# A change to a kernel

A Trainium2 kernel in raw Bass. Each change is traced through the code before it is run; then its result is given, and at the end why.

## The inputs

From the reference program:

~~~python
kernel_name = 'mk_seq_preln_d2_jaxref_r8_c53f82'
~~~

The reference program's inputs, by name, type and shape:

~~~text
L0_attn_x: float32 [2, 1024, 256]
L0_attn_Wq: float32 [256, 256]
L0_attn_Wk: float32 [256, 256]
L0_attn_Wv: float32 [256, 256]
L0_attn_Wo: float32 [256, 256]
L0_ffn_weight: float32 [256, 256]
L0_ffn_gamma: float32 [256]
L0_ffn_beta: float32 [256]
L0_ffn_ln_weight: float32 [256]
L0_ffn_ln_bias: float32 [256]
L1_attn_W_Q: float32 [16, 256, 128]
L1_attn_W_K: float32 [16, 256, 128]
L1_attn_W_V: float32 [16, 256, 128]
L1_attn_W_O: float32 [16, 128, 256]
L1_attn_b_Q: float32 [16, 128]
L1_attn_b_K: float32 [16, 128]
L1_attn_b_V: float32 [16, 128]
L1_attn_b_O: float32 [256]
L1_ffn_gate_weight: float32 [64, 256]
L1_ffn_Wg: float32 [64, 176, 256]
L1_ffn_Wu: float32 [64, 176, 256]
L1_ffn_Wd: float32 [64, 256, 176]
L1_ffn_Sg: float32 [352, 256]
L1_ffn_Su: float32 [352, 256]
L1_ffn_Sd: float32 [256, 352]
~~~

## The kernel

This version passes the check below. Parts that the changes do not touch are left out, as marked.

~~~python
from contextlib import ExitStack
import numpy as np
import concourse.bass as bass
from concourse import mybir
F32 = mybir.dt.float32
F16 = mybir.dt.float16
BF16 = mybir.dt.bfloat16
U32 = mybir.dt.uint32
ALU = mybir.AluOpType
ACT = mybir.ActivationFunctionType
AX = mybir.AxisListType
ds = bass.ds
P = 128
B, S, D = 2, 1024, 256
T = B * S
NT = T // P
BT = S // P
DC = D // P
# ... lines 19 to 23 left out
E, M, C = 64, 176, 96
MH = M // 2
K, NG, TG = 6, 8, 3
# ... lines 27 to 31 left out
OOB = 65536
ZD = 24
def constants():
# ... lines 35 to 42 left out
    before = (np.arange(P)[:, None] < np.arange(P)[None, :]).astype(np.float32)
    iota = np.broadcast_to(np.arange(C, dtype=np.float32), (P, C))
    token = np.arange(T, dtype=np.float32).reshape(NT, P).T
    last = np.where(np.arange(P) == C - 1, OOB, -T).astype(np.float32)[:, None]
# ... lines 47 to 51 left out
def build(nc, t_in, out):
    g = Prog()
    with ExitStack() as ctx:
        def sb(name, shape, dt=F32, c=ctx):
            return c.enter_context(nc.sbuf_tensor(name, shape, dt))
        made = {}
        def sem(name):
            if name not in made:
                made[name] = ctx.enter_context(nc.semaphore(name))
            return made[name]
        g.sb, g.sem, g.t = sb, sem, t_in
        g.bank = [ctx.enter_context(nc.psum_tensor(f"bank{i}", [P, 2, 512], F32)) for i in range(4)]
        g.x = sb("x", [P, NT, D])
        g.identf = sb("identf", [P, P])
# ... lines 66 to 73 left out
        g.lrows = nc.dram_tensor("last_rows", (E, D), F32, kind="Internal").ap()
# ... lines 75 to 98 left out
def load(nc, g):
    s_x, s_c, s_v = g.sem("ld_x"), g.sem("ld_const"), g.sem("ld_cast")
    with ExitStack() as c:
        maskf = g.sb("maskf", [P, P], F32, c)
        with nc.Block() as block:
            @block.sync
            def _(sp):
                sp.dma_start(g.identf[:, :], g.t["c_ident"]).then_inc(s_c, 16)
                sp.dma_start(maskf[:, :], g.t["c_mask"]).then_inc(s_c, 16)
                sp.dma_start(g.x[:, :, :], g.t["x"].rearrange("b (n p) d -> p (b n) d", p=P)).then_inc(s_x, 16)
            @block.gpsimd
            def _(pool):
                pool.memset(g.zero[:, :], 0.0)
            @block.vector
            def _(dve):
                dve.wait_ge(s_c, 32)
                dve.tensor_copy(g.identh[:, :], g.identf[:, :]).then_inc(s_v, 1)
                dve.tensor_copy(g.identb[:, :], g.identf[:, :]).then_inc(s_v, 1)
                dve.tensor_copy(g.maskb[:, :], maskf[:, :]).then_inc(s_v, 1)
                dve.wait_ge(s_x, 16)
                dve.wait_ge(s_v, 3)
def norm(nc, g, tag, kind, loads=None, pool_work=None):
    s_sq, s_ch = [g.sem(f"{tag}_{n}") for n in ("sqrt", "chain")]
    s_st, s_ag, s_xn, s_tr = [g.sem(f"n_{n}") for n in ("stats", "aggr", "xn", "tr")]
# ... lines 123 to 126 left out
    with ExitStack() as c:
# ... lines 128 to 135 left out
        with nc.Block() as block:
            def evac(eng, p):
                eng.wait_ge(s_tr, N0 // 2 + p + 1)
                for c_ in range(DC):
# ... lines 140 to 147 left out
                    elif kind == "ffn":
                        ins = eng.activation(dst, src, ACT.Identity, bias=g.lnb[:, c_:c_ + 1],
                                             scale=g.lnw[:, c_:c_ + 1])
# ... lines 151 to 154 left out
            def _(dve):
# ... lines 156 to 161 left out
                if tag == "n0":
                    for t in range(NT):
                        dve.bn_stats(st[:, t, :], g.x[:, t, :]).then_inc(s_st, 1)
                for t in range(NT):
                    if tag == "n0":
                        dve.wait_ge(s_st, N0 + t + 1)
# ... lines 168 to 188 left out
                for t in range(NT):
                    dve.tensor_scalar(xn[:, t, :], g.x[:, t, :], g.mean[:, t:t + 1], g.rstd[:, t:t + 1],
                                      ALU.subtract, ALU.mult).then_inc(s_xn, 1)
# ... lines 192 to 203 left out
            def _(act):
                for lv in range(levels):
                    act.wait_ge(s_ch, 3 if lv == 0 else 11)
                    act.activation(sq[:, :], ve, ACT.Sqrt).then_inc(s_sq, 1)
                if kind == "split":
                    for p in range(NT // 2):
                        act.wait_ge(s_tr, N0 // 2 + p + 1)
                        for c_ in range(DC):
                            act.activation(g.xs[0][:, c_, p * 256:(p + 1) * 256],
                                           g.bank[p % 2][:, 0, c_ * 256:(c_ + 1) * 256], ACT.Copy).then_inc(s_hi, 1)
                else:
                    for p in range(0, NT // 2, 2):
                        evac(act, p)
            @block.tensor
            def _(pe):
                for p in range(NT // 2):
                    pe.wait_ge(s_xn, N0 + 2 * p + 2)
                    if p >= 2:
                        pe.wait_ge(s_ev[p % 2], N0 // 4 + p // 2)
                    for c_ in range(DC):
                        for j in range(2):
                            ins = pe.transpose(g.bank[p % 2][:, 0, (2 * c_ + j) * P:(2 * c_ + j + 1) * P],
                                               xn[:, 2 * p + j, c_ * P:(c_ + 1) * P], g.identf[:, :])
                    ins.then_inc(s_tr, 1)
            @block.gpsimd
            def _(pool):
                if pool_work:
                    pool_work(pool)
            @block.sync
            def _(sp):
                if loads:
                    loads(sp)
                if kind == "keep":
                    xv = g.xrows.rearrange("(n p) d -> p n d", p=P)
                    for q in range(4):
                        sp.wait_ge(s_xn, N0 + 4 * q + 4)
                        sp.dma_start(xv[:, 4 * q:4 * q + 4, :], xn[:, 4 * q:4 * q + 4, :]).then_inc(s_kept, 16)
                    sp.wait_ge(s_kept, 64)
# ... lines 242 to 246 left out
def ffn_weights(g, c):
    s_in, s_scale, s_ab, s_all, s_sg = [g.sem(f"fw_{n}") for n in ("in", "scale", "absmax", "all", "sign")]
# ... lines 249 to 265 left out
    def scaled(dve):
        dve.wait_ge(s_all, 1)
        dve.tensor_scalar(gam[:, :], gam[:, :], am[:, 1:2], None, ALU.mult).then_inc(s_scale, 1)
# ... lines 269 to 287 left out
def l0_qkv(nc, g, sign, absmax, all_reduce, scaled):
    w, rope = g.w0, g.rope
    s_mm, s_sw = g.sem("q0_mm"), g.sem("q0_scaled")
    s_rot, s_v, s_add, s_hi, s_lo = [g.sem(f"q0_{n}") for n in ("rot", "v", "add", "hi", "lo")]
    with ExitStack() as c:
        rot = [g.sb(f"rot{i}", [P, 2, 2 * D], F32, c) for i in range(2)]
        with nc.Block() as block:
            @block.tensor
            def _(pe):
                pe.wait_ge(s_sw, 1)
                for t in range(NT):
                    if t >= 2:
                        pe.wait_ge(s_rot, t - 1)
                        pe.wait_ge(s_v, t - 1)
                    for half in range(2):
                        cols = slice(0, 512) if half == 0 else slice(512, 768)
                        for c_ in range(DC):
                            ins = pe.matmul(g.bank[2 * half + t % 2][:, 0, 0:cols.stop - cols.start],
                                            g.xT[:, c_, t * P:(t + 1) * P], w[:, c_, cols],
                                            start=(c_ == 0), stop=(c_ == DC - 1))
                    ins.then_inc(s_mm, 1)
            @block.vector
            def _(dve):
                absmax(dve)
                dve.tensor_scalar(w[:, :, D:2 * D], w[:, :, D:2 * D], float(DH0) ** -0.5, None,
                                  ALU.mult).then_inc(s_sw, 1)
# ... lines 314 to 322 left out
                for t in range(NT):
                    dve.wait_ge(s_mm, t + 1)
                    ps = g.bank[t % 2][:, 0, :]
# ... lines 326 to 343 left out
            def _(pool):
                all_reduce(pool)
                for t in range(NT):
                    pool.wait_ge(s_rot, t + 1)
                    r = rot[t % 2]
                    pool.tensor_tensor(r[:, 0, :], r[:, 0, :], r[:, 1, :], ALU.add).then_inc(s_add, 1)
            @block.scalar
            def _(act):
                sign(act)
                for t in range(NT):
                    act.wait_ge(s_mm, t + 1)
                    hs = slice(t // BT * H, (t // BT + 1) * H)
                    act.activation(g.v0[:, hs, t % BT, :], g.bank[2 + t % 2][:, 0, 0:D].rearrange(
                        "p (h d) -> p h d", d=DH0), ACT.Copy).then_inc(s_v, 1)
                    act.wait_ge(s_add, t + 1)
                    r = rot[t % 2][:, 0, :].rearrange("p (q h d) -> p q h d", q=2, h=H)
                    for q in range(2):
                        ins = act.activation(g.qk[:, hs, t % BT, q, 0:DH0], r[:, q], ACT.Copy)
                    ins.then_inc(s_hi, 1)
def l0_attention(nc, g, w_begin, w_split, w_load, w_store):
# ... lines 364 to 383 left out
    with ExitStack() as c:
# ... lines 385 to 407 left out
        with nc.Block() as block:
# ... lines 409 to 481 left out
            def max_scores(pe, t, m, s):
# ... lines 483 to 487 left out
                ps = s1_place(t)
                keys = kT[s].rearrange("p t d -> p (t d)")
                for c4 in range(-(-(i + 1) // 4)):
                    w_ = min(4, i + 1 - 4 * c4) * P
                    diag = c4 == i // 4
# ... lines 493 to 563 left out
            def _(act):
                def zt_copy(q):
                    act.wait_ge(pv_ready, q + 2)
                    act.activation(zts[:, :], zT, ACT.Copy).then_inc(zt_out, 1)
                def pair(which, p, n0, s0):
                    for h in range(2):
                        n, s = n0 + h, s0 + h
                        for k in range(BT):
                            act.wait_ge(st_ready, n * BT + (k + 1))
                            if which != "first" and h == 0 and k == 0:
                                act.wait_ge(pv_ready, p)
                            kb = ORDER[k]
                            act.activation(pT[s][:, off[kb]:off[kb + 1]], ST[k % 2][:, 0:(BT - kb) * P],
                                           ACT.Exp).then_inc(e_ready, 1)
                            if which != "first" and h * BT + k == ZT_STEP:
                                zt_copy(p - 1)
                all_pairs(act, pair)
                zt_copy(NP - 1)
# ... lines 582 to 618 left out
def l1_weights(g, c):
# ... lines 620 to 622 left out
    parts = [g.sb(f"pw_part{i}", [P, 2, DC * 3 * P], F16, c) for i in range(2)]
    scale = g.sb("pw_scale", [P, 1], F32, c)
# ... lines 625 to 630 left out
    def begin(pool):
        pool.memset(scale[:, :], float(DH1) ** -0.5).then_inc(s_set, 1)
        pool.wait_ge(s_set, 1)
    def split(pool, q):
        n, at = width(q), done(q)
        pool.wait_ge(s_in[q % 2], 16 * (q // 2 + 1))
        if q < H:
            wq = w[q % 2].rearrange("p (c n) -> p c n", c=DC)[:, :, 0:P]
            pool.tensor_tensor(wq, wq, scale[:, :].unsqueeze(2).to_broadcast([P, DC, P]), ALU.mult).then_inc(s_split, 1)
# ... lines 640 to 643 left out
        pool.tensor_copy(parts[q % 2][:, 0, 0:n], w[q % 2][:, 0:n]).then_inc(s_split, 1)
        pool.wait_ge(s_split, at + 1)
        pool.tensor_tensor(parts[q % 2][:, 1, 0:n], w[q % 2][:, 0:n], parts[q % 2][:, 0, 0:n],
                           ALU.subtract).then_inc(s_split, 1)
    def load(sp, q):
        if q >= 2:
            sp.wait_ge(s_split, done(q - 1))
        src = g.t["wqkv1"][q].rearrange("p c n -> p (c n)") if q < H else \
            g.t["wo1"][:, 2 * (q - H):2 * (q - H) + 2, :].rearrange("p h n -> p (h n)")
        sp.dma_start(w[q % 2][:, 0:width(q)], src).then_inc(s_in[q % 2], 16)
    def store(sp, q):
        sp.wait_ge(s_split, done(q + 1))
        out = g.w1h[q] if q < H else g.wo1h[:, :, (q - H) * 2 * D:(q - H + 1) * 2 * D].rearrange("a p n -> p a n")
        sp.dma_start(out, parts[q % 2][:, :, 0:width(q)]).then_inc(g.s_parts[q % 2], 16)
    return begin, split, load, store
LAG = 5
PSCALE = 32768.0
NCH = 6
def l1_fetch(g, eng, n, par, first):
    sem = g.sem("a1_w_first") if first else g.sem(f"a1_w{par}")
# ... lines 664 to 666 left out
def l1_attention(nc, g, b):
    PREP = {0: 0, 1: 1, 3: 2, 4: 3, 6: 4, 7: 5}
    NBUF = 4
# ... lines 670 to 678 left out
    def all_heads(eng, head):
# ... lines 680 to 683 left out
        head(eng, N0 + H - 1, 1, "last")
    def steps(which):
        return range(BT + (LAG + 1 if which == "last" else 0))
# ... lines 687 to 690 left out
    with ExitStack() as c:
        probs = [g.sb(f"a1{b}_p{i}", [P, max(blocks[i::NBUF]) * P], F32, c) for i in range(NBUF)]
        parts = [g.sb(f"a1{b}_ph{i}", [P, 2 * max(blocks[i::NBUF]) * P], F16, c) for i in range(NBUF)]
# ... lines 694 to 727 left out
        def prep_hi(act, k, par, n):
# ... lines 729 to 734 left out
            else:
                act.activation(prep_dst(k, par, 0), G_ps[k % 2], ACT.Copy).then_inc(g_hi, 1)
        def prep_lo(dve, k, par, n):
            dve.wait_ge(g_hi, n * NCH + (k + 1))
            if k < 4:
                ins = dve.scalar_tensor_tensor(prep_dst(k, par, 1), G_ps[k % 2], g.bias[par][:, k // 2:k // 2 + 1],
                                               prep_dst(k, par, 0), ALU.add, ALU.subtract)
# ... lines 742 to 744 left out
        def prep_due(which, j):
            if j > BT - 1 and which == "last":
# ... lines 747 to 749 left out
            return None if which == "last" or j - 1 not in PREP else (PREP[j - 1], False)
# ... lines 751 to 756 left out
        with nc.Block() as block:
            @block.sync
            def _(sp):
                for n in range(N0, N0 + H):
                    for j in range(BT):
                        w_ = 2 * blocks[j] * P
                        sp.wait_ge(p_lo, n * BT + (j + 1))
                        if n * BT + j >= NBUF:
                            sp.wait_ge(v_done, n * BT + (j + 1 - NBUF))
                        sp.dma_start_transpose(turned[j % NBUF][:, 0:2 * blocks[j], :],
                                               parts[j % NBUF][:, 0:w_]).then_inc(pt_in[j % NBUF], 16)
            @block.gpsimd
            def _(pool):
                def next_weights(n, par):
# ... lines 771 to 774 left out
                    pool.tensor_tensor(g.bias[par][:, :], g.bqk[:, ds(hb, 1), :].rearrange("p o q -> p (o q)"),
                                       g.bscale[:, :], ALU.mult).then_inc(b_ready, 1)
                    l1_fetch(g, pool, hb, par, False)
                def head(eng, n, par, which, more):
                    for j in range(BT):
# ... lines 780 to 782 left out
                        eng.tensor_tensor(rinv[:, par, j:j + 1], rinv[:, par, j:j + 1], g.pscale[:, :],
                                          ALU.mult).then_inc(r_ready, 1)
# ... lines 785 to 789 left out
                for par in range(2):
                    head(pool, N0 + H - 2 + par, par, "last", b + 1 < B)
            @block.tensor
            def _(pe):
# ... lines 794 to 801 left out
                def scores(eng, n, par, at_start, j):
# ... lines 803 to 808 left out
                    ps = S_ps[j % 4]
                    for c4 in range(-(-nb // 4)):
                        w_ = min(4, nb - 4 * c4) * P
                        diag = c4 == i // 4
                        for a, k_ in PARTS:
                            ins = eng.matmul(ps[:, c4 * 512:c4 * 512 + w_], qT[par][a][:, i * P:(i + 1) * P],
                                             kT[par][k_][:, c4 * 512:c4 * 512 + w_],
                                             start=(a, k_) == PARTS[0],
                                             stop=(a, k_) == PARTS[-1] and not diag)
                        if diag:
                            ins = eng.matmul(ps[:, i * P:(i + 1) * P], g.identb[:, :], g.maskb[:, :],
# ... lines 820 to 837 left out
                def head(eng, n, par, which):
                    for j in steps(which):
                        if j + 1 < BT:
                            scores(eng, n, par, which == "first" and b == 0, j + 1)
                        elif j + 1 == BT and which != "last":
                            scores(eng, n + 1, 1 - par, False, 0)
                        if j in PREP and which != "last":
# ... lines 845 to 857 left out
            def _(act):
                for k in range(NCH):
                    prep_hi(act, k, 0, N0)
                def head(eng, n, par, which):
                    for j in steps(which):
                        if (e := earlier(which, j, LAG + 1)) is not None and e[0] in (3, 7):
# ... lines 864 to 866 left out
                            eng.activation(z_dst(nn, jj // 4, 0), z_src, ACT.Copy,
                                           scale=1.0 / PSCALE).then_inc(z_hi, 1)
# ... lines 869 to 879 left out
                        if (e := earlier(which, j, 1)) is not None:
# ... lines 881 to 886 left out
                            eng.activation(parts[slot][:, 0:w_], probs[slot][:, 0:w_], ACT.Copy,
                                           scale=rinv[:, p_, jj:jj + 1]).then_inc(p_hi, 1)
                all_heads(act, head)
            @block.vector
            def _(dve):
# ... lines 892 to 898 left out
                def head(eng, n, par, which):
                    for j in steps(which):
# ... lines 901 to 905 left out
                        if (e := earlier(which, j, LAG + 1)) is not None and e[0] in (3, 7):
# ... lines 907 to 910 left out
                            eng.scalar_tensor_tensor(z_dst(nn, half, 1), z_src, 1.0 / PSCALE,
                                                     z_dst(nn, half, 0), ALU.mult,
# ... lines 913 to 915 left out
                        elif j + 1 == BT and which != "last":
# ... lines 917 to 920 left out
                        if (e := earlier(which, j, 2)) is not None:
# ... lines 922 to 925 left out
                            eng.scalar_tensor_tensor(parts[slot][:, w_:2 * w_], probs[slot][:, 0:w_],
                                                     rinv[:, p_, jj:jj + 1], parts[slot][:, 0:w_],
                                                     ALU.mult, ALU.subtract).then_inc(p_lo, 1)
                all_heads(dve, head)
def proj_out1(nc, g, b):
    PARTS = [(0, 0), (0, 1), (1, 0)]
    s_mm, s_add, s_bo, s_bv, s_c = [g.sem(f"o1_{n}") for n in ("mm", "add", "bo", "bv_part", "const")]
    N0 = b * BT
    with nc.Block() as block:
        @block.tensor
        def _(pe):
            if b == 0:
                pe.wait_ge(s_bv, 2)
                for h in range(H):
                    for a, w_ in PARTS:
                        ins = pe.matmul(g.bank[0][:, 0, 0:D], g.bvp[:, a, h:h + 1].to_broadcast([P, P]),
                                        g.wo1p[w_][:, h, :], start=(h == 0 and (a, w_) == PARTS[0]),
                                        stop=(h == H - 1 and (a, w_) == PARTS[-1]))
                ins.then_inc(s_bv, 1)
            for n in range(BT):
                if n >= 2:
                    pe.wait_ge(s_add, N0 + n - 1)
                for h in range(H):
                    for a, w_ in PARTS:
                        ins = pe.matmul(g.bank[2 + n % 2][:, 0, 0:D], g.z[a][:, h, n * P:(n + 1) * P],
                                        g.wo1p[w_][:, h, :], start=(h == 0 and (a, w_) == PARTS[0]),
                                        stop=(h == H - 1 and (a, w_) == PARTS[-1]))
                ins.then_inc(s_mm, 1)
        @block.vector
        def _(dve):
            if b == 0:
                dve.tensor_copy(g.bvp[:, 0, :], g.bv[:, :]).then_inc(s_bv, 1)
                dve.wait_ge(s_bv, 1)
                dve.tensor_tensor(g.bvp[:, 1, :], g.bv[:, :], g.bvp[:, 0, :], ALU.subtract).then_inc(s_bv, 1)
                dve.wait_ge(s_bv, 3)
                dve.tensor_tensor(g.bo[:, :], g.bank[0][:, 0, 0:D], g.bo[:, :], ALU.add).then_inc(s_c, 1)
            for n in range(BT):
                t = b * BT + n
                dve.wait_ge(s_mm, N0 + n + 1)
                dve.wait_ge(s_bo, N0 + n + 1)
                dve.tensor_tensor(g.x[:, t, :], g.bank[2 + n % 2][:, 0, 0:D], g.x[:, t, :],
                                  ALU.add).then_inc(s_add, 1)
                if n:
                    dve.wait_ge(s_add, N0 + n)
                    dve.bn_stats(g.stats[:, t - 1, :], g.x[:, t - 1, :])
            dve.wait_ge(s_add, N0 + BT)
            dve.bn_stats(g.stats[:, b * BT + BT - 1, :], g.x[:, b * BT + BT - 1, :])
        @block.gpsimd
        def _(pool):
            pool.wait_ge(s_c, 1)
            for n in range(BT):
                pool.tensor_tensor(g.x[:, b * BT + n, :], g.x[:, b * BT + n, :], g.bo[:, :],
                                   ALU.add).then_inc(s_bo, 1)
def proj_out0(nc, g):
    s_t, s_c, s_mm, s_add, s_z = [g.sem(f"o0_{n}") for n in ("turn", "copy", "mm", "add", "z")]
    with ExitStack() as c:
        g.z = g.sb("z0", [P, NT, D], F32, c)
        zT = [g.sb(f"o0_zT{i}", [P, DC, P], F32, c) for i in range(2)]
        with nc.Block() as block:
            @block.tensor
            def _(pe):
                def out(n):
# ... lines 988 to 993 left out
                    ins.then_inc(s_mm, 1)
                for n in range(NT):
# ... lines 996 to 998 left out
                    for k in range(DC):
                        ins = pe.transpose(g.bank[n % 2][:, 0, k * P:(k + 1) * P],
                                           g.z[:, n, k * P:(k + 1) * P], g.identf[:, :])
# ... lines 1002 to 1006 left out
            def _(dve):
                def add(n):
                    dve.wait_ge(s_mm, n + 1)
                    dve.tensor_tensor(g.x[:, n, :], g.bank[2 + n % 2][:, 0, 0:D], g.x[:, n, :],
                                      ALU.add).then_inc(s_add, 1)
# ... lines 1012 to 1014 left out
                for n in range(NT):
                    dve.wait_ge(s_t, n + 1)
                    if n >= 2:
                        dve.wait_ge(s_mm, n - 1)
                    dve.tensor_copy(zT[n % 2][:, :, :], g.bank[n % 2][:, 0, 0:DC * P].rearrange(
                        "p (k q) -> p k q", k=DC)).then_inc(s_c, 1)
                    if n:
                        add(n - 1)
                    if n >= 2:
                        row_stats(n - 2)
                add(NT - 1)
# ... lines 1026 to 1028 left out
            def _(act):
                for t in range(NT):
                    b0 = t // BT
                    src = g.zl[:, b0 * H:(b0 + 1) * H, (t % BT) * DH0:(t % BT + 1) * DH0]
                    act.activation(g.z[:, t, :].rearrange("p (h d) -> p h d", d=DH0), src,
                                   ACT.Copy).then_inc(s_z, 1)
def l0_ffn(nc, g):
    s_mm, s_bt, s_add = [g.sem(f"f0_{n}") for n in ("mm", "beta", "add")]
    with nc.Block() as block:
        @block.tensor
        def _(pe):
            for t in range(NT):
                if t >= 4:
                    pe.wait_ge(s_add, t - 3)
                for c_ in range(DC):
                    ins = pe.matmul(g.bank[t % 4][:, 0, 0:D], g.xT[:, c_, t * P:(t + 1) * P], g.wf[:, c_, :],
                                    start=(c_ == 0), stop=(c_ == DC - 1))
                ins.then_inc(s_mm, 1)
        @block.gpsimd
        def _(pool):
            for t in range(NT):
                pool.tensor_tensor(g.x[:, t, :], g.x[:, t, :], g.beta[:, :], ALU.add).then_inc(s_bt, 1)
        @block.vector
        def _(dve):
            for t in range(NT):
                dve.wait_ge(s_mm, t + 1)
                dve.wait_ge(s_bt, t + 1)
                dve.tensor_tensor(g.x[:, t, :], g.bank[t % 4][:, 0, 0:D], g.x[:, t, :], ALU.add).then_inc(s_add, 1)
                if t:
                    dve.wait_ge(s_add, t)
                    dve.bn_stats(g.stats[:, t - 1, :], g.x[:, t - 1, :])
            dve.wait_ge(s_add, NT)
            dve.bn_stats(g.stats[:, NT - 1, :], g.x[:, NT - 1, :])
def l1_buffers(nc, g, c2):
    g.wsplit = [g.sb(f"wsplit{i}", [P, 2, DC, 3 * P], F16, c2) for i in range(2)]
    g.xs = [g.sb(f"x_part{a}", [P, DC, T], F16, c2) for a in range(2)]
    g.vs = [[g.sb(f"v_part{i}{a}", [P, BT, P], F16, c2) for a in range(2)] for i in range(2)]
    g.z = [g.sb(f"z1_part{a}", [P, H, S], F16, c2) for a in range(2)]
    g.wo1p = [g.sb(f"wo1_part{a}", [P, H, D], F16, c2) for a in range(2)]
    g.bqk = g.sb("bqk1", [P, H, 2], F32, c2)
    g.bv = g.sb("bv1", [P, H], F32, c2)
    g.bias = [g.sb(f"bias{i}", [P, 2], F32, c2) for i in range(2)]
    g.bscale = g.sb("bscale", [P, 2], F32, c2)
    g.pscale = g.sb("p_scale", [P, 1], F32, c2)
    g.bo = g.sb("bo1", [P, D], F32, c2)
    g.bvp = g.sb("bv_part", [P, 2, H], F16, c2)
# ... lines 1075 to 1084 left out
    def scales(pool):
        pool.memset(g.bscale[:, 0:1], float(DH1) ** -0.5).then_inc(s_set, 1)
        pool.memset(g.bscale[:, 1:2], 1.0).then_inc(s_set, 1)
        pool.memset(g.pscale[:, :], PSCALE).then_inc(s_set, 1)
        pool.wait_ge(s_set, 3)
        pool.wait_ge(s_in, 48)
        for n in range(2):
            pool.tensor_tensor(g.bias[n][:, :], g.bqk[:, n, :], g.bscale[:, :], ALU.mult).then_inc(b_ready, 1)
    return loads, scales
# ... lines 1094 to 1099 stand in the diff
        g.wk = g.sb("wk", [P, NT, 8], F32, c)
        g.src = g.sb("src", [C, E], U32, c)
        g.dst = g.sb("dst", [C, E], U32, c)
        g.wovT = g.sb("wovT", [E, T], F32, c)
        with ExitStack() as c1:
            g.xn = g.sb("xn", [P, NT, D], F32, c)
            norm(nc, g, "n3", "keep")
        with ExitStack() as c2:
            g.wgu = [g.sb(f"wgu{i}", [P, DC, 2 * M], F32, c2) for i in range(XP)]
# ... lines 1109 to 1117 stand in the diff
    sd = g.sb("sd", [P, NMS, D], F32, c)
    before = g.sb("before", [P, P], F32, c)
    beforeb = g.sb("beforeb", [P, P], BF16, c)
    onesb = g.sb("onesb", [P, P], BF16, c)
    iota = g.sb("iota", [P, C], F32, c)
    token = g.sb("token", [P, NT], F32, c)
    last = g.sb("last", [P, 1], F32, c)
    ph = [g.sb(f"at_slot{i}", [P, NT, C], F16, c) for i in range(2)]
    eh = [g.sb(f"at_expert{i}", [P, NT, 2, E], F16, c) for i in range(2)]
# ... lines 1127 to 1131 left out
    oh = g.sb("onehot", [P, K, NT, E], BF16, c)
# ... lines 1133 to 1141 left out
    v = g.sb("v", [P, K, NT], F32, c)
# ... lines 1143 to 1146 left out
    s_gu, s_sil, s_h, s_dn, s_add = [g.sem(f"r_{n}") for n in ("gu", "silu", "h", "down", "add")]
# ... lines 1148 to 1150 left out
    g.s_wgu = [g.sem(f"x_wgu{i}") for i in range(XB // 2)]
# ... lines 1152 to 1158 left out
    with nc.Block() as block:
        @block.sync
        def _(sp):
            for dst, name in ((gate, "gate"), ):
                sp.dma_start(dst[:, :, :], g.t[name].rearrange("(c p) n -> p c n", p=P)).then_inc(s_in, 16)
            sp.dma_start(before[:, :], g.t["c_before"]).then_inc(s_in, 16)
            sp.dma_start(iota[:, :], g.t["c_iota"]).then_inc(s_in, 16)
            sp.dma_start(token[:, :], g.t["c_token"]).then_inc(s_in, 16)
            sp.dma_start(last[:, :], g.t["c_last"]).then_inc(s_in, 16)
            sp.dma_start(sgu[:, :, :], g.t["sgu"]).then_inc(s_w, 16)
            for i, (m, w_) in enumerate(SM):
                sp.dma_start(sd[0:w_, i, :], g.t["sd"][m:m + w_, :]).then_inc(s_w, 16)
            for e in range(XP):
                sp.dma_start(g.wgu[e][:, :, :], g.t["wgu"][e]).then_inc(g.s_wgu[e // 2], 16)
                sp.dma_start(g.wd[e][:, :, :], g.t["wd"][e]).then_inc(g.s_wgu[e // 2], 16)
        gu_steps = [(q, m) for q in range(NQ) for m in range(NMS)]
        @block.tensor
        def _(pe):
# ... lines 1177 to 1217 left out
            for q in range(NQ):
                if q >= 2:
                    pe.wait_ge(s_we, q - 1)
                for j in range(4):
                    ins = pe.transpose(g.bank[2 + q % 2][0:E, 1, j * P:(j + 1) * P], msc[:, 4 * q + j, :],
                                       g.identf[:, :])
                ins.then_inc(s_wt, 1)
            for k in range(K):
# ... lines 1226 to 1231 left out
                for t in range(NT):
                    ins = pe.matmul(g.bank[0][0:C, 1, 0:2 * E], ph[k % 2][:, t, :],
                                    eh[k % 2][:, t, :, :].rearrange("p a e -> p (a e)"),
                                    start=(k == 0 and t == 0), stop=(k == K - 1 and t == NT - 1))
                ins.then_inc(s_used, 1)
            for t in range(2 * K + 2, NT):
                shared_down(t)
        @block.scalar
        def _(act):
            act.wait_ge(s_ex, 1)
            act.activation(sc[:, :, :], tmp[:, :, :], ACT.Exp).then_inc(s_ex, 1)
            for n in range(len(gu_steps)):
                act.wait_ge(s_gu, n + 1)
                if n >= 2:
                    act.wait_ge(s_h, n - 1)
                w_ = SM[gu_steps[n][1]][1]
                act.activation(sg[n % 2][0:w_, :], g.bank[2][0:w_, n % 2, :], ACT.Silu).then_inc(s_sil, 1)
            for q in range(NQ):
                act.wait_ge(s_wt, q + 1)
                act.activation(g.wovT[:, q * 512:(q + 1) * 512], g.bank[2 + q % 2][0:E, 1, :],
                               ACT.Copy).then_inc(s_we, 1)
        @block.vector
        def _(dve):
# ... lines 1255 to 1260 left out
            def shared_sum(t):
                dve.wait_ge(s_dn, t + 1)
                dve.tensor_tensor(g.x[:, t, :], down_bank(t), g.x[:, t, :], ALU.add).then_inc(s_add, 1)
            done = 0
            def shared(upto):
                nonlocal done
                while done < upto:
# ... lines 1268 to 1270 left out
                    dve.tensor_tensor(hT[0:w_, m, q * 512:(q + 1) * 512], g.bank[3][0:w_, done % 2, :],
                                      sg[done % 2][0:w_, :], ALU.mult).then_inc(s_h, 1)
# ... lines 1273 to 1283 left out
            chained(dve.tensor_reduce(rs, sc[:, :, :], AX.X, ALU.add))
            chained(dve.reciprocal(rs, rs))
            chained(dve.tensor_tensor(sc[:, :, :], sc[:, :, :], rs.unsqueeze(2).to_broadcast([P, NT, E]), ALU.mult))
# ... lines 1287 to 1296 left out
            for k in range(TG):
                chained(dve.tensor_tensor(gmask[:, min(k, 1)], gid, gif[:, :, k:k + 1].to_broadcast([P, NT, NG]),
                                          ALU.is_equal))
                if k:
                    chained(dve.tensor_tensor(gmask[:, 0], gmask[:, 0], gmask[:, 1], ALU.add))
            chained(dve.tensor_tensor(msc.rearrange("p t (a b) -> p (t a) b", b=GS),
                                      sc.rearrange("p t (a b) -> p (t a) b", b=GS),
                                      gmask[:, 0].rearrange("p t a -> p (t a)").unsqueeze(2).to_broadcast(
                                          [P, NT * NG, GS]), ALU.mult))
            shared(4)
            for t in range(NT):
                ins = dve.max(g.wk[:, t, :], msc[:, t, :])
            chained(ins)
            for t in range(NT):
                ins = dve.max_index(gi[:, t, :], g.wk[:, t, :], msc[:, t, :])
# ... lines 1312 to 1315 left out
            for k in range(K):
                chained(dve.tensor_tensor(oh[:, k], eid, gif[:, :, k:k + 1].to_broadcast([P, NT, E]), ALU.is_equal))
                dve.nop().then_inc(s_oh, 1)
                if k:
                    chained(dve.tensor_tensor(mask[:, :, :], oh[:, 0] if k == 1 else mask[:, :, :], oh[:, k], ALU.add))
                shared(7 + k)
            for t in range(NT):
                chained(dve.tensor_tensor(cm[:, t + 1, :], cm[:, t, :], mask[:, t, :], ALU.add))
# ... lines 1324 to 1326 left out
            chained(dve.tensor_scalar(cnt[:, :], count, -1.0, None, ALU.add))
            chained(dve.scalar_tensor_tensor(msc[:, :, :], pos, C - 1.5, mask[:, :, :], ALU.is_gt, ALU.mult))
            chained(dve.tensor_tensor(msc[:, :, :], msc[:, :, :], sc[:, :, :], ALU.mult))
# ... lines 1330 to 1332 left out
            chained(dve.tensor_scalar(slot[:, :, :], pos, C - 1.5, float(OOB), ALU.is_gt, ALU.mult))
            chained(dve.tensor_tensor(tmp[:, :, :], tmp[:, :, :], slot[:, :, :], ALU.mult))
            chained(dve.tensor_scalar(slot[:, :, :], pos, float(C - 1), None, ALU.min))
            chained(dve.tensor_tensor(slot[:, :, :], slot[:, :, :], tmp[:, :, :], ALU.add))
            for k in range(K):
                chained(dve.tensor_tensor(tmp[:, :, :], slot[:, :, :], oh[:, k], ALU.mult))
                chained(dve.tensor_reduce(v[:, k, :], tmp[:, :, :], AX.X, ALU.add))
# ... lines 1340 to 1345 left out
            dve.wait_ge(s_used, K)
            dve.tensor_copy(g.src[:, :], picked[:, 0, :])
            chained(dve.tensor_copy(dtmp[:, 0, :], picked[:, 0, :]))
            chained(dve.scalar_tensor_tensor(dtmp[:, 0, :], picked[:, 1, :], float(T), dtmp[:, 0, :],
                                             ALU.mult, ALU.add))
            chained(dve.tensor_scalar(dtmp[:, 1, :], picked[:, 1, :], 0.5, float(OOB), ALU.is_lt, ALU.mult))
            chained(dve.scalar_tensor_tensor(dtmp[:, 0, :], dtmp[:, 1, :], last[0:C, 0:1], dtmp[:, 0, :],
                                             ALU.add, ALU.add))
            chained(dve.tensor_copy(g.dst[:, :], dtmp[:, 0, :]))
            for t in range(2 * K, NT):
                shared_sum(t)
        @block.gpsimd
        def _(pool):
            pool.wait_ge(s_in, 80)
            for k in range(K):
                pool.wait_ge(s_oh, k + 1)
                if k >= 2:
                    pool.wait_ge(s_used, k - 1)
                pool.tensor_tensor(eh[k % 2][:, :, 0, :], oh[:, k], token[:, :].unsqueeze(2).to_broadcast(
# ... lines 1365 to 1371 stand in the diff
    xeT = [g.sb(f"x_T{i}", [P, 2, DC, C], F32, c) for i in range(2)]
# ... lines 1373 to 1378 stand in the diff
    s_t, s_tc, s_gu, s_sil, s_h, s_dn, s_o = [g.sem(f"x_{n}") for n in ("t", "tc", "gu", "silu", "h", "down", "o")]
    ROWS_IN = XG * 16
    s_scat = [g.sem(f"x_scatter{i}") for i in range(NR)]
    s_free = g.sem("x_out_free")
    with nc.Block() as block:
        @block.sync
        def _(sp):
            for e in range(XP, XB):
                sp.dma_start(g.wgu[e][:, :, :], g.t["wgu"][e]).then_inc(g.s_wgu[e // 2], 16)
                sp.dma_start(g.wd[e][:, :, :], g.t["wd"][e]).then_inc(g.s_wgu[e // 2], 16)
            with sp.Fori(1, E // XB) as i:
                for s in range(XB):
                    sp.wait_ge(s_dn, i * XB + (s - XB + 3))
                    sp.dma_start(g.wgu[s][:, :, :], g.t["wgu"][ds(i * XB + s, 1), :, :, :].rearrange(
# ... lines 1393 to 1398 stand in the diff
                pool.indirect_dma_start(out=rows[e % XB // XG][:, e % XG, :], out_offset=None, in_=g.xrows,
                                        in_offset=bass.IndirectOffsetOnAxis(ap=g.src[:, e:e + 1], axis=0),
                                        bounds_check=T - 1, oob_is_err=False).then_inc(s_row[e % XB // XG], 16)
            for e in range(XB):
                gather(e)
            for e in range(E):
                pool.wait_ge(s_o, e + 3)
                pool.indirect_dma_start(out=g.krows, out_offset=bass.IndirectOffsetOnAxis(
                    ap=g.dst[:, e:e + 1], axis=0), in_=orow[e % XB // XG][:, e % XG, :], in_offset=None,
                    bounds_check=K * T - 1, oob_is_err=False).then_inc(s_scat[e % XB // XG], 16)
                if e >= XG and e % XG == 2:
                    done = e // XG - 1
                    pool.wait_ge(s_scat[done % NR], ROWS_IN * (done // NR + 1))
                    pool.nop().then_inc(s_free, 1)
                if e + XB < E:
                    pool.wait_ge(s_t, e // 2 + 1)
                    gather(e + XB)
            for i in range(NR):
                pool.wait_ge(s_scat[i], ROWS_IN * (E // XB))
        @block.tensor
        def _(pe):
            def turn_pair(p_num, s):
                if s % XG == 0:
                    pe.wait_ge(s_row[s // XG], p_num * (2 * ROWS_IN // XB) + (ROWS_IN - ROWS_IN * s // XB))
                pe.wait_ge(s_tc, p_num + 1)
                b_ = g.bank[0][:, (s // 2) % 2, :]
                for a in range(2):
                    for c_ in range(DC):
                        o = (a * DC + c_) * C
                        ins = pe.transpose(b_[:, o:o + C], rows[s // XG][:, (s + a) % XG, c_ * P:(c_ + 1) * P],
                                           g.identf[0:C, 0:C])
                ins.then_inc(s_t, 1)
            def gu(e, s, half_e):
                pe.wait_ge(s_tc, half_e + 3)
                pe.wait_ge(g.s_wgu[s // 2], e * (64 // XB) + (64 - 64 // XB * s))
# ... lines 1434 to 1449 left out
            turn_pair(0, 0)
            gu(0, 0, 0)
            def one_pass(i, more):
                for s in range(XB):
                    if s % 2 == 0 and (more or s + 2 < XB):
                        turn_pair(i * (XB // 2) + (s // 2 + 1), (s + 2) % XB)
                    if more or s + 1 < XB:
                        gu(i * XB + (s + 1), (s + 1) % XB, i * (XB // 2) + (s + 1) // 2)
                    down(i * XB + s, s)
# ... lines 1459 to 1464 stand in the diff
            def one_pass(i, more):
                for s in range(XB):
                    if s % 2 == 0 and (more or s + 2 < XB):
                        step_turn(i * (XB // 2) + (s // 2 + 1), (s + 2) % XB)
                    if more or s + 1 < XB:
                        step_expert(i * XB + (s + 1), (s + 1) % XB)
                    step_down(i, i * XB + s, s)
            with eng.Fori(0, E // XB - 1) as i:
                one_pass(i, True)
            one_pass(E // XB - 1, False)
        @block.scalar
        def _(act):
            act.nop().then_inc(s_o, 2)
            for i in range(NR):
                act.nop().then_inc(s_out[i], 16)
            act.nop().then_inc(s_free, NR)
# ... lines 1481 to 1484 left out
                    "p (m c) -> p m c", c=C), ACT.Silu).then_inc(s_sil, 1)
            def out_rows(i, e, s):
                act.wait_ge(s_dn, e + 3)
                if s % XG == 0:
                    act.wait_ge(s_out[s // XG], i * 16 + 16)
                    act.wait_ge(s_free, i * NR + (s // XG + 1))
                act.activation(orow[s // XG][:, s % XG, :], g.bank[2][0:C, s % 2, 0:D], ACT.Copy).then_inc(s_o, 1)
                if s % XG == XG - 1:
                    act.wait_ge(s_o, e + 3)
# ... lines 1494 to 1501 stand in the diff
            dve.nop().then_inc(s_h, 2)
            def turned(p_num, s):
                dve.wait_ge(s_t, p_num + 1)
                dve.wait_ge(s_gu, p_num * 2 + 2)
                dve.tensor_copy(xeT[(s // 2) % 2].rearrange("p a c n -> p (a c n)"),
                                g.bank[0][:, (s // 2) % 2, 0:2 * DC * C]).then_inc(s_tc, 1)
            def product(e, s):
                dve.wait_ge(s_sil, e + 1)
                dve.wait_ge(s_dn, e + 1)
# ... lines 1511 to 1563 stand in the diff
    from concourse import mybir as _mybir
    from concourse.bass_utils import run_bass_kernel_spmd as _run
    a = {k: _np.asarray(v) for k, v in inputs.items()}
    host = {
        "x": a["L0_attn_x"],
        "wqkv0": _np.concatenate([a["L0_attn_Wq"].T, a["L0_attn_Wk"].T, a["L0_attn_Wv"].T], axis=1),
        "wo0": a["L0_attn_Wo"].T,
        "ffn_w": a["L0_ffn_weight"].T,
        "gamma": a["L0_ffn_gamma"],
# ... lines 1573 to 1598 left out
~~~

## The check

Each version is built for the chip and then run in the instruction-level simulator with its race detector on. The run must end, and the outputs must be finite and agree with the reference within bounds. A version can fail by a data race, a semaphore race, a deadlock, NaN or inf, wrong values, a read of memory that it has not written, or a refusal by the build. The simulator fills memory that was never written with NaN and refuses most reads of bytes that still belong to an earlier tile. The race detector takes semaphore waits and drains, with what follows from them, as order. Queue order serves between TensorE's matmuls and transposes, except in the row-tile case below; on another engine it does not order a compute instruction's write after an earlier compute instruction's read, whatever the distance. It also counts as data races, when nothing orders them, two engines on one PSUM bank and 32-partition quadrant, reads included; two matmuls from different row tiles of one tiling mode into one bank and quadrant; and two Pool instructions in which different Q7 cores both read or both write the same 16 partitions, the cores being counted from each operand's start partition. A wait on an engine's compute instruction covers its earlier compute instructions. Most reads of SBUF or PSUM bytes last written under another tensor's name are refused, padding included.

## Change 1, to the kernel above

~~~diff
--- before.py
+++ after.py
@@ -1094,6 +1094,7 @@
 XB = 16
 XG = 4
 XP = 10
+KD = 3
 def moe(nc, g, out):
     with ExitStack() as c:
         g.xT = g.sb("xT1", [P, DC, T], F32, c)
@@ -1109,9 +1110,9 @@
             g.wd = [g.sb(f"wd{i}", [MH, 2, D], F32, c2) for i in range(XP)]
             with ExitStack() as c3:
                 router(nc, g, c3)
-            experts(nc, g, c2)
-        with ExitStack() as c4:
-            combine(nc, g, c4, out)
+            with ExitStack() as c4:
+                parts = combine(g, c4, out)
+            experts(nc, g, c2, *parts)
 def router(nc, g, c):
     gate = g.sb("gate", [P, DC, E], F32, c)
     sgu = g.sb("sgu", [P, DC, 2 * MS], F32, c)
@@ -1365,7 +1366,7 @@
                     [P, NT, E]), ALU.mult).then_inc(s_eh, 1)
                 pool.tensor_scalar(eh[k % 2][:, :, 1, :], oh[:, k], float(k + 1), None, ALU.mult).then_inc(s_eh, 1)
             pool.wait_ge(g.s_zero, 16 * ZD)
-def experts(nc, g, c):
+def experts(nc, g, c, c_load, c_matmul, c_weigh, c_store):
     g.wgu += [g.sb(f"wgu{i}", [P, DC, 2 * M], F32, c) for i in range(XP, XB)]
     g.wd += [g.sb(f"wd{i}", [MH, 2, D], F32, c) for i in range(XP, XB)]
     rows = [g.sb(f"x_rows{i}", [C, XG, D], F32, c) for i in range(XB // XG)]
@@ -1373,6 +1374,7 @@
     sg = [g.sb(f"x_sg{i}", [MH, 2, C], F32, c) for i in range(2)]
     h = [g.sb(f"x_h{i}", [MH, 2, C], F32, c) for i in range(2)]
     orow = [g.sb(f"x_o{i}", [C, XG, D], F32, c) for i in range(XB // XG)]
+    g.diag = g.sb("c_diag", [P, NT, K - KD, P], F32, c)
     NR = XB // XG
     s_row = [g.sem(f"x_row{i}") for i in range(NR)]
     s_out = [g.sem(f"x_out{i}") for i in range(NR)]
@@ -1393,6 +1395,10 @@
                         "o p c n -> (o p) c n")).then_inc(g.s_wgu[s // 2], 16)
                     sp.dma_start(g.wd[s][:, :, :], g.t["wd"][ds(i * XB + s, 1), :, :, :].rearrange(
                         "o p c n -> (o p) c n")).then_inc(g.s_wgu[s // 2], 16)
+            for i in range(NR):
+                sp.wait_ge(s_scat[i], ROWS_IN * (E // XB))
+                sp.wait_ge(s_out[i], 16 * (E // XB) + 16)
+            c_load(sp)
         @block.gpsimd
         def _(pool):
             def gather(e):
@@ -1459,6 +1465,7 @@
             with pe.Fori(0, E // XB - 1) as i:
                 one_pass(i, True)
             one_pass(E // XB - 1, False)
+            c_matmul(pe)
         def walk(eng, step_turn, step_expert, step_down):
             step_turn(0, 0)
             step_expert(0, 0)
@@ -1494,8 +1501,7 @@
                     act.dma_start(g.lrows[ds(e - (XG - 1), XG), :].rearrange("(o e) d -> o e d", o=1),
                                   orow[s // XG][C - 1:C, :, :]).then_inc(s_out[s // XG], 16)
             walk(act, lambda p_num, s: None, silu, out_rows)
-            for i in range(NR):
-                act.wait_ge(s_out[i], 16 * (E // XB) + 16)
+            c_store(act)
         @block.vector
         def _(dve):
             dve.nop().then_inc(s_tc, 2)
@@ -1511,53 +1517,54 @@
                 dve.tensor_tensor(h[s % 2][:, :, :], g.bank[1][0:MH, s % 2, 2 * C:4 * C].rearrange(
                     "p (m c) -> p m c", c=C), sg[s % 2][:, :, :], ALU.mult).then_inc(s_h, 1)
             walk(dve, turned, product, lambda i, e, s: None)
-def combine(nc, g, c, out):
+            c_weigh(dve)
+def combine(g, c, out):
     NB = 8
     rows = [g.sb(f"c_rows{i}", [P, K, D], F32, c) for i in range(NB)]
     last = g.sb("c_last", [E, D], F32, c)
     s_g = [g.sem(f"c_load{i}") for i in range(NB)]
-    s_acc, s_st, s_l, s_mm = g.sem("c_acc"), g.sem("c_store"), g.sem("c_last"), g.sem("c_mm")
+    s_acc, s_st, s_l, s_mm, s_dg, s_xs = [g.sem(f"c_{n}") for n in ("acc", "store", "last", "mm", "diag", "sum")]
     ov = out.rearrange("b (n p) d -> p (b n) d", p=P)
     kv = g.krows.rearrange("(k n p) d -> p n k d", n=NT, p=P)
-    STEPS = K + 1
-    with nc.Block() as block:
-        @block.scalar
-        def _(act):
-            act.dma_start(last[:, :], g.lrows).then_inc(s_l, 16)
-            for t in range(NT):
-                if t >= NB:
-                    act.wait_ge(s_acc, STEPS * ((t - NB) // 2 * 2 + 2))
-                act.dma_start(rows[t % NB][:, :, :], kv[:, t, :, :]).then_inc(s_g[t % NB], 16)
-        @block.tensor
-        def _(pe):
-            pe.wait_ge(s_l, 16)
-            for t in range(NT):
-                if t >= 4:
-                    pe.wait_ge(s_acc, STEPS * ((t - 4) // 2 * 2 + 2))
-                pe.matmul(g.bank[t % 4][:, 0, 0:D], g.wovT[:, t * P:(t + 1) * P], last[:, :], start=True,
-                          stop=True).then_inc(s_mm, 1)
-        @block.vector
-        def _(dve):
-            for t0 in range(0, NT, 2):
-                for t in (t0, t0 + 1):
-                    dve.wait_ge(s_g[t % NB], 16 * (t // NB + 1))
-                for k in range(STEPS):
-                    for a, t in enumerate((t0, t0 + 1)):
-                        if k:
-                            dve.wait_ge(s_acc, STEPS * t0 + 2 * k + a - 1)
-                        if k < K:
-                            ins = dve.scalar_tensor_tensor(g.x[:, t, :], rows[t % NB][:, k, :], g.wk[:, t, k:k + 1],
-                                                           g.x[:, t, :], ALU.mult, ALU.add)
-                        else:
-                            dve.wait_ge(s_mm, t + 1)
-                            ins = dve.tensor_tensor(g.x[:, t, :], g.bank[t % 4][:, 0, 0:D], g.x[:, t, :], ALU.add)
-                        ins.then_inc(s_acc, 1)
-        @block.sync
-        def _(sp):
-            for t in range(NT):
-                sp.wait_ge(s_acc, STEPS * (t // 2 * 2 + 2))
-                sp.dma_start(ov[:, t, :], g.x[:, t, :]).then_inc(s_st, 16)
-            sp.wait_ge(s_st, 16 * NT)
+    def load(sp):
+        sp.dma_start(last[:, :], g.lrows).then_inc(s_l, 16)
+        for t in range(NT):
+            if t >= NB:
+                sp.wait_ge(s_xs, t - NB + 1)
+            sp.dma_start(rows[t % NB][:, :, :], kv[:, t, :, :]).then_inc(s_g[t % NB], 16)
+    def matmul(pe):
+        pe.wait_ge(s_l, 16)
+        for t in range(NT):
+            if t >= 4:
+                pe.wait_ge(s_xs, t - 3)
+            ps = g.bank[t % 4][:, 0, 0:D]
+            pe.matmul(ps, g.wovT[:, t * P:(t + 1) * P], last[:, :], start=True, stop=False)
+            pe.wait_ge(s_g[t % NB], 16 * (t // NB + 1))
+            pe.wait_ge(s_dg, t + 1)
+            for k in range(KD, K):
+                ins = pe.matmul(ps, g.diag[:, t, k - KD, :], rows[t % NB][:, k, :], start=False, stop=(k == K - 1))
+            ins.then_inc(s_mm, 1)
+    def weigh(dve):
+        for t in range(NT):
+            dve.wait_ge(s_g[t % NB], 16 * (t // NB + 1))
+            for k in range(KD):
+                if k:
+                    dve.wait_ge(s_acc, KD * t + k)
+                dve.scalar_tensor_tensor(g.x[:, t, :], rows[t % NB][:, k, :], g.wk[:, t, k:k + 1],
+                                         g.x[:, t, :], ALU.mult, ALU.add).then_inc(s_acc, 1)
+            dve.wait_ge(s_acc, KD * (t + 1))
+            dve.wait_ge(s_mm, t + 1)
+            dve.tensor_tensor(g.x[:, t, :], g.bank[t % 4][:, 0, 0:D], g.x[:, t, :], ALU.add).then_inc(s_xs, 1)
+    def store(act):
+        for t in range(NT):
+            for k in range(KD, K):
+                ins = act.activation(g.diag[:, t, k - KD, :], g.identf[:, :], ACT.Copy, scale=g.wk[:, t, k:k + 1])
+            ins.then_inc(s_dg, 1)
+        for t in range(NT):
+            act.wait_ge(s_xs, t + 1)
+            act.dma_start(ov[:, t, :], g.x[:, t, :]).then_inc(s_st, 16)
+        act.wait_ge(s_st, 16 * NT)
+    return load, matmul, weigh, store
 def kernel(**inputs):
     import numpy as _np
     import concourse.bacc as _bacc
~~~

### Trace

1. Hunks in order.
- `KD = 3`: new constant.
- `moe`: `combine` now runs before `experts`, inside its own stack `c4`, which closes before `experts` allocates. It returns four functions.
- `experts` signature: takes `c_load, c_matmul, c_weigh, c_store`.
- `g.diag`: [P, 16, 3, 128] F32, 24576 bytes per partition.
- sync: new waits on `s_scat[i]` and `s_out[i]`, then `c_load(sp)`.
- tensor: `c_matmul(pe)` after the last pass.
- scalar: the `s_out` waits are removed and `c_store(act)` added.
- vector: `c_weigh(dve)` added.
- `combine`: its block is gone. k = 0..2 stay on VectorE, k = 3..5 become diagonal matmuls in `g.bank[t % 4][:, 0, 0:D]`. New semaphores are `c_diag` and `c_sum`.

2. What lies under `c_rows` and `c_last`? `c4` closes first, so `experts` reuses those bytes. combine's buffers are 8 x 6144 = 49152 plus 1024, which is 50176. From the same base, `experts` lays out wgu10-15 (6 x 2816 = 16896), wd10-15 (12288, to 29184), x_rows (16384, to 45568), xeT (3072, to 48640) and sg (1536, to 50176). `h`, `orow` and `g.diag` come after that. So the overlay covers wgu10-15, wd10-15, x_rows, xeT and sg. `g.diag`, which ACT may fill while loads arrive, lies outside it.

3. Are all accesses to the overlaid bytes finished before `c_load` writes? sync waits `s_scat[i] >= ROWS_IN * (E // XB)` = 64*4 = 256. Each of the 4 semaphores receives 16 scatters of 16, so 256 is the full count. Scatter 63 waited `s_o >= 66`, and the out copy for e=63 waited `s_dn >= 66`, so PE has finished `down(63)` and everything before it. That covers PE reads of wgu, wd, x_rows and xeT. sg is written by ACT and read by DVE's `product`, whose `s_h` should feed `down`; the PE wait on `s_h` is in left-out lines, but `down` needs h, and the passing version relied on it.

4. Are the DMA writes into those bytes ordered too? For wgu, PE waits e*4 + 64 - 4s; with e = 16i+s that is 64i+64: four DMAs of 16 per pair and round. The gathers are awaited with p_num*8 + 64 - 4s; at p_num = 8i+s/2 this is also 64i+64. At i=3 both are 256, the full totals, before `down(63)`. Every older write is therefore ordered before sync's first combine load.

5. Can the new reads meet bytes under an old name? `last[:, :]` is loaded in full (64 partitions x 256) before the matmul, which waits `s_l >= 16`. `rows[t % NB][:, :, :]` is loaded in full before each reader waits on `s_g`. `g.diag[:, t, 0..2, :]` is written by ACT before `s_dg` reaches t+1; one increment follows three activations, and a wait on the last covers the earlier ones. No unloaded padding is read.

6. DRAM. `g.lrows` is written by ACT's DMAs. `s_out[i]` starts at 16 by nop and gains 16 per round, so 80 is the complete count, and sync waits 16*4+16 = 80. The wait removed from ACT is thus moved to the queue that reads the rows. `g.krows` is covered by step 3 for the scatters. Its zero fill is awaited in `router` with `pool.wait_ge(g.s_zero, 16 * ZD)`, a block earlier.

7. PSUM at the handover. PE's first combine matmul writes bank[0], half 0. Last users were DVE (`turned`) on bank[0], ACT and DVE on bank[1], and ACT on bank[2]. `s_l` can only rise after sync's `s_scat` waits. Those follow ACT's final out copy, hence `down(63)`, hence the silu and product for 63. All PSUM readers are behind it.

8. PSUM inside the combine. For t=4, PE waits `s_xs >= 1`, the add of tile 0 from the same bank. t=9 waits 6, meaning tile 5, also bank 1; t=15 waits 12, tile 11, bank 3. DVE reads tile t only after `s_mm >= t+1`, while PE goes on to the other three banks. No two engines share a bank.

9. The accumulation group: `start=True, stop=False`, then k=3,4 with both false, then k=5 with stop. Output is 128 partitions x 256 columns every time. By the Trainium skill's page on PSUM, the first matmul clears the bank's bits and sets its columns, so the next three add. No other group opens in that bank between.

10. Is the K=64 matmul (`g.wovT`, `last`) followed by K=128 in one bank a row-tile conflict? Both begin at partition 0. The conflict concerns different row tiles of one tiling mode; a 64-row tile at row 0 and the full array are different modes. Queue order applies. This leaves a small doubt, but no stated rule is broken.

11. Values. `diag.T @ rows` gives wk[p,k]*rows[p,k,:]. Zeros off the diagonal multiply other partitions' rows, so those must be finite. Each was already summed into its own output, so each is finite, unwritten ones being zero. k = 0..2 plus 3..5 is all six, plus the last-slot term once.

12. Slot reuse on `c_rows`. Load 8 waits `s_xs >= 1`; load 15 waits 8. `s_xs` for tile t follows `s_mm >= t+1` and DVE's own three reads, with `s_acc >= 3(t+1)`, so PE and DVE are both done with the slot. The second increment of an `s_g` also cannot precede any first-round wait on it.

13. DVE chain. At t=0: waits `s_acc` 1, 2, then 3; at t=7: 22, 23, 24; at t=15: 46, 47, 48. Each read of `g.x[:, t, :]` follows the previous write's semaphore. The output DMA for t waits `s_xs >= t+1`, and nothing writes tile t later. ACT waits 256 on `s_st`, which equals 16*16.

14. Does anything cycle? ACT builds all 48 diagonals without waiting on PE or DVE. Sync issues loads 0..7 freely; PE t=0 needs load 0 and `s_dg` 1; DVE needs `s_mm` 1; then `s_xs` frees load 8 and PE t=4. ACT's output DMAs follow. There is no loop. The final sync waits depend on Pool, whose last scatter waits for ACT rows issued earlier in ACT's queue.

15. Legality and space. ACT Copy with a `[P, 1]` F32 scale from SBUF is legal, matmul operands are both F32 in SBUF, and DVE has one PSUM input. Visible space during `experts`: 17664 for x and the small constants, 25728 for xT, wk, src, dst and wovT, 77824 for weights, 38912 for rows, xeT, sg, h and orow, and 24576 for diag: 184704. The left-out allocations would have to exceed 28 KiB to break about 208 KiB; a zero source of some 4 KiB and small statistics do not suggest that. Using a handle after its stack has closed depends on the builder; the Trainium skill does not say. Names `c_diag` and `c_last` are shared by a tensor and a semaphore, as separate kinds of object.

16. Weighing. The riskiest new access is the load into `c_rows` over live expert buffers. It is closed by `sp.wait_ge(s_scat[i], ROWS_IN * (E // XB))`, with `s_out` at 80 for the last rows. What remains is the handle outliving its stack and the mixed contraction heights in one bank. The forecast is a pass.

Verdict before the run: it passes the check (chance of passing: 84 in 100).

### Result

The version passed the check. It also gave the right result on a Trainium2 chip.

## Why change 1 passed

A near version failed with a data race:

~~~text
RaceCondition: Single-core race (core 0)
WRITE(c_diag) without proper synchronization with prior op READ(x_o0) that updates x_scatter0 to 208, but this WRITE only waited on x_scatter0 >= 192. The prior op is SDMA packets on SWDGE queue 0 (qPoolDynamic) engines 0,1,2,3,4,5,6,7,8,9,10,11,12,13,14,15 (#166 on engine 0).
Prior Instruction I-11234 :  PL DMACopy out=[dt.float32@choice_rows_set:[[256, 12288], [1, 256]]] in=[dt.float32@x_o0_set:[[1024, 96], [1, 256]], dt.uint32@dst_set+48:[[64, 96], [1, 1]], R[Pool_val_12287_11232]] queue=qPoolDynamic mode=Copy oob_is_err=False cce_op=AluOpType.bypass single_packet=False ant_dge_precooked=False  update:S[x_scatter0]+=16
[cut]
~~~

From that version to this one:

~~~diff
--- before.py
+++ after.py
@@ -1095,4 +1095,5 @@
 XG = 4
 XP = 10
+KD = 3
 def moe(nc, g, out):
     with ExitStack() as c:
@@ -1374,4 +1375,5 @@
     h = [g.sb(f"x_h{i}", [MH, 2, C], F32, c) for i in range(2)]
     orow = [g.sb(f"x_o{i}", [C, XG, D], F32, c) for i in range(XB // XG)]
+    g.diag = g.sb("c_diag", [P, NT, K - KD, P], F32, c)
     NR = XB // XG
     s_row = [g.sem(f"x_row{i}") for i in range(NR)]
@@ -1519,8 +1521,6 @@
 def combine(g, c, out):
     NB = 8
-    KD = 3
     rows = [g.sb(f"c_rows{i}", [P, K, D], F32, c) for i in range(NB)]
     last = g.sb("c_last", [E, D], F32, c)
-    diag = g.sb("c_diag", [P, NT, K - KD, P], F32, c)
     s_g = [g.sem(f"c_load{i}") for i in range(NB)]
     s_acc, s_st, s_l, s_mm, s_dg, s_xs = [g.sem(f"c_{n}") for n in ("acc", "store", "last", "mm", "diag", "sum")]
@@ -1543,5 +1543,5 @@
             pe.wait_ge(s_dg, t + 1)
             for k in range(KD, K):
-                ins = pe.matmul(ps, diag[:, t, k - KD, :], rows[t % NB][:, k, :], start=False, stop=(k == K - 1))
+                ins = pe.matmul(ps, g.diag[:, t, k - KD, :], rows[t % NB][:, k, :], start=False, stop=(k == K - 1))
             ins.then_inc(s_mm, 1)
     def weigh(dve):
@@ -1559,5 +1559,5 @@
         for t in range(NT):
             for k in range(KD, K):
-                ins = act.activation(diag[:, t, k - KD, :], g.identf[:, :], ACT.Copy, scale=g.wk[:, t, k:k + 1])
+                ins = act.activation(g.diag[:, t, k - KD, :], g.identf[:, :], ACT.Copy, scale=g.wk[:, t, k:k + 1])
             ins.then_inc(s_dg, 1)
         for t in range(NT):
~~~

The change loads combine's buffers over expert buffers that are in use until the last expert's `down` has run. `c_rows` and `c_last` fill 50176 bytes from the point where `wgu10` starts. That is exactly the span of the six late `wgu` and `wd` pairs, `x_rows`, `xeT` and `x_sg`. sync enters `c_load` only after `sp.wait_ge(s_scat[i], ROWS_IN * (E // XB))`, which orders those accesses; the `s_out` wait covers the rows written to `g.lrows`.

`g.diag` is not behind those waits. ACT fills it straight after its walk. What protects it is its place: `g.diag = g.sb("c_diag", ...)` stands in `experts` after `orow` and is live beside it.

In the near version `diag` was allocated in `combine`, after `last`. It then began at byte 50176 of that span, while `x_h` and `x_o0` began at 50176 and 51712. ACT's last `s_free` wait asks for 3 * 4 + 4 = 16. Less the initial 4, that is 12 completions, so `x_scatter0` is known only to 192. The scatter that takes it to 208 is the first of the last round and may still read `x_o0`, as the message says. The deciding rule is the checker's, shown by the message and borne out by the skill: for an engine's own write, a DMA's reads are over only when that engine is ordered after the DMA's completion, here by a wait on its completion semaphore.

The trace in hindsight. The forecast was right. Step 2 decided it: "`g.diag`, which ACT may fill while loads arrive, lies outside it". Steps 3, 4 and 6 closed the load over the expert buffers, and their 256 and 80 recount correctly.

Step 15 is false in "25728 for xT, wk, src, dst and wovT". The sum is 16384 + 512 + 256 + 256 + 8192 = 25600, so "184704" should be 184576 with the other terms kept.

Its 17664 and "some 4 KiB" rest on left-out lines, as do the `s_h` wait in step 3 and the zero rows in step 11. The result settles the doubts about handles used after their stack closed, about space, and about a K=64 matmul followed by K=128 ones in one bank.

To carry over. When a later phase's buffers are laid over buffers of a block still running, list for each engine its first write to them, and check that this engine is itself ordered after the last accesses to the bytes beneath: compute reads and writes, and DMA reads and writes. A wait on the loading queue does not cover a buffer that another engine fills, unless that engine waits for something issued after it.
